# A change to a kernel

A Trainium2 kernel in raw Bass. Each change is traced through the code before it is run; then its result is given, and at the end why.

## The inputs

The reference program's inputs, by name, type and shape:

~~~text
L0_attn_emb: float32 [8, 256, 128]
L0_attn_W1: float32 [128, 128]
L0_attn_W2: float32 [128, 128]
L0_attn_W3: float32 [128, 128]
L0_attn_Wo: float32 [128, 128]
L0_ffn_Wqkv: float32 [6, 128, 3072]
L0_ffn_q_scale: float32 [6, 64]
L0_ffn_k_scale: float32 [6, 64]
L0_ffn_Wo: float32 [6, 1024, 128]
L0_ffn_ln_g: float32 [6, 128]
L0_ffn_ln_b: float32 [6, 128]
L0_ffn_W1: float32 [6, 128, 682]
L0_ffn_b1: float32 [6, 682]
L0_ffn_W2: float32 [6, 341, 128]
L0_ffn_b2: float32 [6, 128]
L0_c: float32 [8, 128]
L0_wmod: float32 [128, 768]
~~~

## The kernel

This version passes the check below. Parts that the changes do not touch are left out, as marked.

~~~python
from contextlib import ExitStack
import concourse.bass as bass
from concourse import mybir
ACT = mybir.ActivationFunctionType
ALU = mybir.AluOpType
AX = mybir.AxisListType
F32 = mybir.dt.float32
BF16 = mybir.dt.bfloat16
F32R = mybir.dt.float32r
P = 128
B, N, E = 8, 256, 128
T = B * N
DEPTH = 6
AH, AD = 8, 16
# ... lines 15 to 17 left out
H, D = 16, 64
INNER = H * D
W = 32
SPAN = 64
U = N // P
HC = H // 2
VD = D + 1
ON = 66
VW = (H // 2) * (D + 1) + 8
HID = 341
HT = [(0, 128), (128, 128), (256, HID - 256)]
SLOTS = DEPTH * B
# ... lines 30 to 34 left out
CREDIT = 8
C_ID, C_MEAN, C_SUM2, C_MASK = 0, 128, 256, 384
C_ROPE = C_MASK + 2 * SPAN
# ... lines 38 to 40 left out
def build(nc, xT, w1s, w2s, w3T, woT, cT, wmod, wqkv, scales, wo, params, w1, w2, consts, out):
    with ExitStack() as ctx:
# ... lines 43 to 48 left out
        mean_w = cst[:, C_MEAN:C_MEAN + P]
# ... lines 50 to 69 left out
        v_sb = sb("v_sb", [P, U, 4, VW])
# ... lines 71 to 75 left out
        rnorm = sb("rnorm", [P, 2 * H])
        rmax = sb("rmax", [P, H])
        rden = sb("rden", [P, H])
# ... lines 79 to 82 left out
        f_y, f_r = f_a1[:, 1, 0:N], f_a1[:, 1, N:2 * N]
        f_sq = f_a2[:, 0:N]
# ... lines 85 to 89 left out
        def take(at, *shape):
            n = 1
            for s in shape:
                n *= s
            assert at + n <= 14 * 1024
            v = arena[:, at:at + n]
            if len(shape) == 2:
                v = v.rearrange("p (a b) -> p a b", a=shape[0])
            elif len(shape) == 3:
                v = v.rearrange("p (a b c) -> p a b c", a=shape[0], b=shape[1])
            return v
        t_cos = take(0, U, 2, INNER)
        t_sin = take(4096, 2, INNER)
        sq = take(6144, 2, INNER)
# ... lines 104 to 110 stand in the diff
        ln_r = take(6144, NC, CH)
        a_h = take(0, T)
        a_q = take(2048, AG, T // 4)
        a_k = take(6144, AG, T // 4)
        a_w1 = take(11264, AG, 2 * AD)
        a_w2 = take(11520, AG, 2 * AD)
        a_w3 = take(11776, E)
        a_wo = take(11904, E)
        a_cT = take(12032, B)
# ... lines 120 to 134 left out
        ps = ctx.enter_context(nc.psum_tensor("ps", [P, 8, 512], F32))
        def pair_of_banks(g):
            return ps[:, 2 * g:2 * g + 2, :]
# ... lines 138 to 144 left out
        a_turned a_pt_ready a_pv a_o_copied a_o_turned a_recip a_o_ready a_out_mm x1_ready h0_ready
        f_shifted f_mean f_centred f_squared f_var f_log f_rstd f_normed f_scaled
        f_high f_split w1_high w1_ready
# ... lines 148 to 155 stand in the diff
            for c in range(NC):
                ready(pe, c)
                pe.matmul(ps[:, c, :], mean_w, src[:, c, :], start=True, stop=True).then_inc(s["ln_mean"], 1)
            for c in range(NC):
                pe.wait_ge(s["ln_squared"], NC * k + c + 1)
                pe.matmul(ps[:, 4 + c, :], mean_w, ln_sq[:, c, :], start=True, stop=True).then_inc(s["ln_var"], 1)
# ... lines 162 to 171 left out
        def ln_scalar(act, k):
# ... lines 173 to 175 left out
            for c in range(NC):
                act.wait_ge(s["ln_var"], NC * k + c + 1)
                act.activation(ln_r[:, c, :], ps[:, 4 + c, :], ACT.Ln, bias=1e-5).then_inc(s["ln_log"], 1)
                act.wait_ge(s["ln_log"], NC * k + c + 1)
                act.activation(ln_r[:, c, :], ln_r[:, c, :], ACT.Exp, scale=-0.5).then_inc(s["ln_rstd"], 1)
        x1_c = x1[:, :].rearrange("p (c t) -> p c t", c=NC)
        credited = """
        f_shifted f_mean f_centred f_squared f_var f_log f_rstd f_normed f_scaled
        f_high f_split w1_high w1_ready
# ... lines 185 to 192 stand in the diff
            return f >> 3
        def of_sequence(h, f, late=0):
            return h[:, bass.ds((f & (B - 1)) * HP + (1 - late), N)]
        def snap(engine, value):
            return value if isinstance(value, int) else engine.snap(value)
        block = ctx.enter_context(nc.Block())
        @block.sync
        def _(sp):
# ... lines 201 to 214 left out
            def load_out(layer):
                sp.wait_ge(s["projected"], CREDIT + B * layer)
# ... lines 217 to 234 left out
            def move_v(pair, m):
# ... lines 236 to 238 left out
                sp.wait_ge(s["v_moved"], moved)
                sp.wait_ge(s["attended"], CREDIT + 2 * n - 2)
                for w in range(4):
                    for c in range(2):
                        lo, hi = max(W * (w - 1), 0), W * (w + 1)
                        sp.dma_start(v_sb[D * c + SPAN - (hi - lo):D * c + SPAN, m, w, 0:H // 2 * VD],
                                     v_nat[lo:hi, c, :, :].rearrange("p h d -> p (h d)"))\
                          .then_inc(s["v_moved"], 16)
            def carry_v(pair):
                moved, done = CREDIT + 16 * (18 * pair + 8), CREDIT + 4 * pair
                sp.wait_ge(s["v_moved"], moved)
                sp.wait_ge(s["attended"], done)
                for c in range(2):
                    sp.dma_start(v_sb[D * c:D * c + W, 1, 0, 0:H // 2 * VD],
                                 v_sb[D * c + W:D * c + SPAN, 0, 3, 0:H // 2 * VD]).then_inc(s["v_moved"], 16)
# ... lines 254 to 278 left out
            for c in range(NC):
                sp.wait_ge(s["final_done"], 2 * c + 2)
                sp.dma_start(out[:, CH * c:CH * c + CH], x1[:, CH * c:CH * c + CH]).then_inc(s["stored"], 16)
            sp.wait_ge(s["stored"], 16 * NC)
        @block.gpsimd
        def _(pool):
            pool.memset(v_sb[:, :, :, :], 1.0).then_inc(s["a_zeroed"], 1)
# ... lines 286 to 299 left out
                pool.wait_ge(s["x_split"], CREDIT + 2 * n + 2)
            def rotate(pair, m, j):
                n = 2 * pair + m
# ... lines 303 to 316 stand in the diff
                                   cst[:, C_ROPE + 4 * D * m:C_ROPE + 4 * D * (m + 1)]
                                   .rearrange("p (k d) -> p k d", k=4), scl[:, :, :], ALU.mult)\
                    .then_inc(s["rope_odd" if m else "rope_even"], B)
            def split_weights(layer, j):
                pool.wait_ge(s["w_high"], CREDIT + 3 * layer + j + 1)
                w = slice(INNER * j, INNER * j + INNER)
# ... lines 323 to 328 left out
            def divide(f):
                pool.wait_ge(s["f_rstd"], CREDIT + f + 1)
                pool.wait_ge(s["f_centred"], CREDIT + f + 1)
                pool.wait_ge(s["f_split"], CREDIT + f)
                pool.tensor_tensor(f_y, f_c, f_r, ALU.mult).then_inc(s["f_normed"], 1)
            def scale_norm(f):
                pool.wait_ge(s["f_normed"], CREDIT + f + 1)
                pool.wait_ge(s["p_n_loaded"], 16 * layer_of(f) + 16)
                pool.sem_inc(s["pool_waited"], 1)
                pool.tensor_scalar(f_y, f_y, par[:, L_G:L_G + 1], par[:, L_B:L_B + 1],
                                   ALU.mult, ALU.add).then_inc(s["f_scaled"], 1)
            def rest(f):
                pool.wait_ge(s["f_high"], CREDIT + f + 1)
                pool.tensor_tensor(f_lo[:, :], f_y, f_hi[:, :].bitcast(F32), ALU.subtract).then_inc(s["f_split"], 1)
            def slot(g, norm=True, ahead=True, more=True, after=None, layer=None):
# ... lines 344 to 350 stand in the diff
                        split_weights(layer, 2)
                    low(g + 1, 1)
                if norm:
                    scale_norm(f)
                if ahead:
# ... lines 356 to 362 stand in the diff
                    if after == 6:
                        split_weights(layer, 1)
                    if more:
# ... lines 366 to 368 left out
                if ahead:
# ... lines 370 to 378 left out
            pool.wait_ge(s["a_v_staged"], 2 * AH)
            pool.memset(v_sb[:, :, :, :], 1.0).then_inc(s["zeroed"], 1)
            low(0, 0)
# ... lines 382 to 388 stand in the diff
            slot(0, norm=False)
            slot(1, norm=False)
            slot(2, after=2, layer=0)
            with pool.Fori(0, DEPTH - 1) as layer:
# ... lines 393 to 409 left out
        def _(pe):
            pe.wait_ge(s["mod_loaded"], 32)
            pe.wait_ge(s["silu_ready"], 1)
            for k in range(6):
                mm = pe.matmul(ps[:, 7, B * k:B * k + B], a_wm[:, E * k:E * k + E], a_sil, start=True, stop=True)
            mm.then_inc(s["mod_mm"], 1)
# ... lines 416 to 422 left out
            for u in range(T // P):
                mm = pe.matmul(ps[:, 4 + u // 4, P * (u % 4):][:, 0:P], a_h[:, P * u:P * u + P], a_w3,
                               start=True, stop=True)
            mm.then_inc(s["a_v_mm"], 1)
            for n, w in enumerate((a_w1, a_w2)):
                for g in range(AG):
# ... lines 429 to 431 left out
                    for j in range(4):
                        mm = pe.matmul(ps[32 * j:32 * j + 32, i % 4, :], w[:, g, :],
                                       a_h[:, CH * j:CH * j + CH], start=True, stop=True)
                    mm.then_inc(s["a_proj"], 1)
# ... lines 436 to 445 left out
            def a_scores(i, k, half):
                pe.wait_ge(s["a_staged"], 2 * i + 2)
                pe.wait_ge(s["a_exped"], CREDIT + 8 * i - 4 + 4 * half)
                for q in range(4):
                    j, c = 2 * half + q % 2, q // 2
                    mm = pe.matmul(ps[:, j, N * c:N * c + N], a_qs[32 * j:32 * j + 32, k, c, :],
                                   a_ks[32 * j:32 * j + 32, k, :], start=True, stop=True,
                                   tile_position=(32 * j, 0))
                mm.then_inc(s["a_scored"], 1)
            def a_turn(i, half):
                pe.wait_ge(s["a_exped"], CREDIT + 8 * i + 4 * half + 4)
                pe.wait_ge(s["a_pt_ready"], CREDIT + 2 * i + half)
                for q in range(4):
                    for kh in range(2):
                        mm = pe.transpose(ps[:, 4 + q // 2, P * (2 * (q % 2) + kh):][:, 0:P],
                                          a_p[:, 4 * half + q, P * kh:P * kh + P], ident)
                mm.then_inc(s["a_turned"], 1)
            def a_attend(i, k):
# ... lines 464 to 467 left out
                for c in range(2):
                    for kh in range(2):
                        for j in range(4):
                            mm = pe.matmul(ps[32 * j:32 * j + 32, 6, P * c:P * c + P], a_vs[:, k, j, kh, :],
                                           a_pt[:, 2 * j + c, kh, :], start=(kh == 0), stop=(kh == 1),
                                           tile_position=(0, 32 * j), skip_group_check=True)
                mm.then_inc(s["a_pv"], 1)
            def a_turn_o(i):
                pe.wait_ge(s["a_o_copied"], i + 1)
                pe.wait_ge(s["a_o_ready"], CREDIT + i)
                for c in range(2):
                    mm = pe.transpose(ps[:, 7, P * c:P * c + P], a_of[:, c, :], ident)
# ... lines 480 to 501 left out
            for b in range(B):
                for c in range(2):
                    mm = pe.matmul(ps[:, b // 2, N * (b % 2) + P * c:][:, 0:P],
                                   a_o[:, b // 2, c, b % 2, :, :].rearrange("p h d -> p (h d)"), a_wo,
                                   start=True, stop=True)
                if b % 2:
                    mm.then_inc(s["a_out_mm"], 1)
# ... lines 509 to 511 left out
            def q(pair, m):
                n = 2 * pair + m
                pe.wait_ge(s["x_split"], CREDIT + 2 * n + 2)
                pe.wait_ge(s["o_copied"], CREDIT + n - 2)
# ... lines 516 to 530 left out
            def project_in(m, j, bank):
# ... lines 532 to 534 left out
                for c in range(2):
                    w = slice(INNER * j + 512 * c, INNER * j + 512 * c + 512)
                    pe.matmul(ps[:, bank + c, :], x_hi[:, m, :], wqkv_lo[:, w], start=False, stop=False)
                    mm = pe.matmul(ps[:, bank + c, :], x_hi[:, m, :], wqkv_hi[:, w], start=False, stop=True)
                return mm
            def turn(bank, c, src):
                width = src.shape[1]
                for t in range(2):
                    r = slice(64 * t, 64 * t + 64)
                    mm = pe.transpose(ps[0:width, bank + t, 64 * c:64 * c + 64], src[r], ident[r, r],
                                      tile_position=(64 * t, 0))
                return mm
            def turn_k(pair, m):
                n = 2 * pair + m
                pe.wait_ge(s["k_scaled"], CREDIT + n + 1)
                if m:
                    pe.wait_ge(s["att_done"], CREDIT + pair)
# ... lines 552 to 558 stand in the diff
                mm.then_inc(s["k_turned"], 1)
# ... lines 560 to 566 stand in the diff
                mm.then_inc(s["q_turned"], 1)
            def scores(pair, m, g):
                n = 2 * pair + m
                if g == 0:
                    pe.wait_ge(s["q_copied"], CREDIT + n + 1)
                    pe.wait_ge(s["k_copied"], CREDIT + n + 1)
                    pe.sem_inc(s["pe_waited"], 1)
# ... lines 574 to 580 left out
                for hh in range(4):
                    for w in range(4):
                        for c in range(2):
                            r = slice(D * c, D * c + D)
                            mm = pe.matmul(ps[W * w:W * w + W, 4 * g + c, SPAN * hh:SPAN * hh + SPAN],
                                           q_t[r, 4 * g + hh, W * w:W * w + W],
                                           k_t[r, 4 * g + hh, P * m + W * w:P * m + W * w + SPAN],
                                           start=False, stop=(hh == 3), skip_group_check=True,
                                           tile_position=(D * c, W * w))
                mm.then_inc(s["scored"], 1)
# ... lines 591 to 628 stand in the diff
                pe.wait_ge(s["centred"], CREDIT + 4 * pair + 5 if not isinstance(pair, int) or pair < SLOTS - 1
                           else CREDIT + 4 * pair + 4)
                for c in range(H // 2):
                    mm = pe.matmul(ps[:, 0, 0:N], wo_sb[:, c, :], o_t[:, c, :], start=(c == 0),
                                   stop=(c == H // 2 - 1), skip_group_check=True)
# ... lines 634 to 645 stand in the diff
                pe.matmul(out, w1_hi[:, k, w], f_lo[:, :], start=False, stop=False, skip_group_check=True)
                return pe.matmul(out, w1_hi[:, k, w], f_hi[:, :], start=False, stop=True, skip_group_check=True)
            def gates_up(f):
                pe.wait_ge(s["f_split"], CREDIT + f + 1)
                pe.wait_ge(s["w1_ready"], CREDIT + f + 1)
                g = f + LAG if not isinstance(f, int) else min(f + LAG, SLOTS - 1)
                pe.wait_ge(s["v_copied"], CREDIT + 2 * g + 2)
                up(ps[:, 7, 0:N], 1, 2).then_inc(s["f_gate_up"], 1)
                pe.wait_ge(s["centred"], CREDIT + 4 * g + 1)
                up(ps[:, 1, 0:N], 1, 0)
                up(ps[:, 1, N:2 * N], 1, 1).then_inc(s["f_gate_up"], 1)
            def values_up(f):
# ... lines 658 to 660 left out
                pe.wait_ge(s["att_done"], CREDIT + (f + LAG if not isinstance(f, int) else min(f + LAG, SLOTS)))
                up(ps[:, 0, 0:N], 0, 2).then_inc(s["f_value_up"], 1)
            def down(f):
                pe.wait_ge(s["f_prod"], CREDIT + 3 * f + 3)
                pe.wait_ge(s["w_2_loaded"], 32 * layer_of(f) + 32)
                for i in range(3):
                    size = HT[i][1]
                    mm = pe.matmul(ps[:, 0, 0:N], w2_sb[0:size, i, :], f_a[0:size, i, :],
                                   start=(i == 0), stop=(i == 2))
                mm.then_inc(s["f_down"], 1)
            def slot(g, out=True, ff=True, ahead=True):
                scores(g, 0, 0)
                scores(g, 0, 1)
                if ahead:
# ... lines 675 to 678 left out
                    project_out(g - 1)
                if ahead:
                    k(g + 1, 0, gates=ff)
# ... lines 682 to 719 stand in the diff
                values_up(f)
                down(f)
            pe.wait_ge(s["zeroed"], 6)
# ... lines 723 to 735 left out
            slot(2, ff=False)
            with pe.Fori(LAG, SLOTS - 1) as g:
                slot(pe.snap(g))
# ... lines 739 to 745 stand in the diff
                last_down(f)
        @block.scalar
        def _(act):
            act.preload_act_table_set("natural_log_exp_and_others")
            act.wait_ge(s["mod_loaded"], 32)
            act.activation(a_sil, a_cT, ACT.Exp, scale=-1.0).then_inc(s["silu_e"], 1)
            act.wait_ge(s["mod_mm"], 1)
            act.activation(mod[:, :, :].rearrange("p k b -> p (k b)"), ps[:, 7, 0:6 * B], ACT.Copy)\
               .then_inc(s["mod_ready"], 1)
            ln_scalar(act, 0)
            def round_weights(layer, j):
# ... lines 757 to 759 left out
                act.activation(wqkv_hi[:, w], wqkv_sb[:, w], ACT.Copy).then_inc(s["w_high"], 1)
# ... lines 761 to 769 left out
            for a in range(4):
                for r in range(4):
                    act.activation(a_v[32 * r:32 * r + 32, :, :, :, 0:AD]
# ... lines 773 to 775 left out
                                   ACT.Copy).then_inc(s["a_v_ready"], 1)
            for g in range(AG):
                act.wait_ge(s["a_summed"], g + 1)
                act.activation(a_k[:, g, :], ps[:, 4 + g % 2, :], ACT.Copy).then_inc(s["a_k_ready"], 1)
            def a_exps(i, half):
                act.wait_ge(s["a_negated"], 2 * i + half + 1)
                act.wait_ge(s["a_turned"], CREDIT + 2 * i - 1 + half)
                for q in range(4):
                    k = 4 * half + q
                    act.activation(a_p[:, k, :], ps[:, 2 * half + q // 2, N * (q % 2):][:, 0:N], ACT.Exp,
                                   bias=a_nmax[:, k:k + 1], scale=AH ** -0.5).then_inc(s["a_exped"], 1)
# ... lines 787 to 814 left out
            def high(pair, m):
# ... lines 816 to 819 left out
                act.activation(x_hi[0:64, m, :], h0[0:64, bass.ds(col + 1, P)], ACT.Copy).then_inc(s["x_high"], 1)
                act.activation(x_hi[64:128, m, :], h0[64:128, bass.ds(col, P)], ACT.Copy).then_inc(s["x_high"], 1)
            def square_of(pair, m, j):
                n = 2 * pair + m
                act.wait_ge(s["roped"], CREDIT + 4 * n + 2 * j + 2)
                act.wait_ge(s["normed"], CREDIT + 2 * n)
                act.activation(sq[:, j, :], pair_of_banks((1, 3)[j]).rearrange("p a b -> p (a b)"),
                               ACT.Square).then_inc(s["squared"], 1)
            def inverse_norms(pair, m):
                n = 2 * pair + m
                act.wait_ge(s["guarded"], CREDIT + n + 1)
                act.activation(norml[:, :], norm2[:, :], ACT.Ln, scale=2.0 ** 24).then_inc(s["logged"], 1)
                act.wait_ge(s["logged"], CREDIT + n + 1)
                act.wait_ge(s["q_scaled"], CREDIT + n)
                act.wait_ge(s["k_scaled"], CREDIT + n)
                act.activation(rnorm[:, :], norml[:, :], ACT.Exp, scale=-0.5, bias=8.317766166719343)\
                   .then_inc(s["inverted"], 1)
            def copy_q(pair, m):
                n = 2 * pair + m
                act.wait_ge(s["q_turned"], CREDIT + n + 1)
                act.wait_ge(s["scored"], CREDIT + 2 * n)
# ... lines 841 to 843 left out
            def copy_k(pair, m):
                n = 2 * pair + m
                act.wait_ge(s["k_turned"], CREDIT + n + 1)
                act.wait_ge(s["scored"], CREDIT + 2 * n)
                src = pair_of_banks(0).rearrange("p t (c k) -> p t c k", c=8)
                act.activation(k_t[:, :, W + P * m:W + P * m + P].rearrange("p c (t k) -> p t c k", t=2), src,
                               ACT.Copy).then_inc(s["k_copied"], 1)
            def copy_v(pair, m):
                act.wait_ge(s["v_proj"], CREDIT + 2 * pair + m + 1)
                act.wait_ge(s["v_moved"], CREDIT + 16 * (18 * pair + 8 * m))
                act.activation(v_nat[:, :, :, 0:D].rearrange("p c h d -> p h c d"),
                               pair_of_banks(3).rearrange("p a (h c d) -> p (a h) c d", h=4, c=2),
                               ACT.Copy).then_inc(s["v_copied"], 1)
            def exps(pair, m, g):
                n = 2 * pair + m
                act.wait_ge(s["centred"], CREDIT + 2 * n + g + 1)
                v = s_sb[:, g, :, :].rearrange("p h k -> p (h k)")
                act.activation(v, v, ACT.Exp).then_inc(s["exped"], 1)
            def copy_p(pair, m):
                n = 2 * pair + m
                act.wait_ge(s["p_turned"], CREDIT + n + 1)
                act.wait_ge(s["attended"], CREDIT + 2 * n)
                act.activation(p_t.rearrange("p c (t k) -> p t c k", t=2),
                               pair_of_banks(2).rearrange("p t (c k) -> p t c k", c=8), ACT.Copy)\
# ... lines 868 to 877 stand in the diff
                act.wait_ge(s["f_centred"], CREDIT + f)
                act.activation(f_x[0:64], of_sequence(h1, f)[0:64], ACT.Copy).then_inc(s["f_shifted"], 1)
                act.activation(f_x[64:128], of_sequence(h1, f, 1)[64:128], ACT.Copy).then_inc(s["f_shifted"], 1)
            def square(f):
                act.wait_ge(s["f_centred"], CREDIT + f + 1)
                act.wait_ge(s["f_var"], CREDIT + f)
                act.activation(f_sq, f_c, ACT.Square).then_inc(s["f_squared"], 1)
# ... lines 885 to 891 stand in the diff
                act.wait_ge(s["f_scaled"], CREDIT + f + 1)
                act.wait_ge(s["f_value_up"], CREDIT + 2 * f)
                act.activation(f_hi[:, :], f_y, ACT.Copy).then_inc(s["f_high"], 1)
            def gates(f):
# ... lines 896 to 898 left out
                for i in (2, 0, 1):
                    size = HT[i][1]
                    if i != 1:
                        act.wait_ge(s["f_gate_up"], CREDIT + 2 * f + (1 if i == 2 else 2))
                    act.activation(f_g[0:size, i, :], ps[0:size, 7 if i == 2 else 1, N * (i % 2):][:, 0:N], ACT.Gelu,
# ... lines 904 to 915 stand in the diff
                if ahead:
                    square_of(g + 1, 0, 0)
                    square_of(g + 1, 0, 1)
# ... lines 919 to 923 left out
                if ahead:
                    copy_v(g + 1, 0)
                    inverse_norms(g + 1, 0)
                exps(g, 1, 0)
                if norm:
                    round_norm(g - 2)
                if after == 6:
                    round_weights(layer, 0)
# ... lines 932 to 952 stand in the diff
                    copy_v(g + 1, 1)
                    inverse_norms(g + 1, 1)
# ... lines 955 to 959 left out
            square_of(0, 0, 0)
            square_of(0, 0, 1)
# ... lines 962 to 995 left out
        def _(dve):
            for name in credited:
                dve.sem_inc(s[name], CREDIT)
            dve.wait_ge(s["silu_e"], 1)
            dve.tensor_scalar(a_sil, a_sil, 1.0, None, ALU.add).then_inc(s["silu_1"], 1)
            dve.wait_ge(s["silu_1"], 1)
            dve.reciprocal(a_sil, a_sil).then_inc(s["silu_r"], 1)
            dve.wait_ge(s["silu_r"], 1)
            dve.tensor_tensor(a_sil, a_sil, a_cT, ALU.mult).then_inc(s["silu_ready"], 1)
# ... lines 1005 to 1102 left out
            def modulate(b):
                dve.wait_ge(s["ln_normed"], NC + b // 2 + 1)
                dve.tensor_scalar(h0[:, HP * b + 1:HP * b + HP], xc[:, N * b:N * b + N], mod[:, 4, b:b + 1],
                                  mod[:, 3, b:b + 1], ALU.mult, ALU.add).then_inc(s["h0_ready"], 1)
            def rope_products(pair, m, j):
# ... lines 1108 to 1111 left out
                dve.wait_ge(s["rope_added"], CREDIT + 2 * n - 1 + j)
                src = pair_of_banks((1, 3)[j])
                tc, ts = rope[:, m, 2 * j, :], rope[:, m, 2 * j + 1, :]
                dve.tensor_tensor(t_cos[:, m, j, :].rearrange("p (h d) -> p h d", h=H),
                                  src.rearrange("p a (h d) -> p (a h) d", h=8),
                                  tc.unsqueeze(1).to_broadcast([P, H, D]), ALU.mult).then_inc(s["roped"], 1)
                dve.tensor_tensor(t_sin[:, j, :].rearrange("p (h s d) -> p h s d", h=H, s=2),
                                  src.rearrange("p a (h s d) -> p (a h) s d", h=8, s=2)[:, :, ::-1, :],
                                  ts.rearrange("p (s d) -> p s d", s=2).unsqueeze(1)
                                  .to_broadcast([P, H, 2, D // 2]), ALU.mult).then_inc(s["roped"], 1)
            def norms(pair, m):
                n = 2 * pair + m
                for j in range(2):
                    dve.wait_ge(s["squared"], CREDIT + 2 * n + 1 + j)
                    dve.wait_ge(s["logged"], CREDIT + n)
                    dve.tensor_reduce(norm2[:, H * j:H * j + H], sq[:, j, :].rearrange("p (h d) -> p h d", h=H),
                                      AX.X, ALU.add).then_inc(s["normed"], 1)
                dve.wait_ge(s["normed"], CREDIT + 2 * n + 2)
                dve.tensor_scalar(norm2[:, :], norm2[:, :], 1e-24, None, ALU.max).then_inc(s["guarded"], 1)
            def centre(pair, m, g):
                n = 2 * pair + m
                dve.wait_ge(s["scored"], CREDIT + 2 * n + g + 1)
                src = pair_of_banks(2 * g)[:, :, 0:4 * SPAN].rearrange("p a (h k) -> p a h k", h=4)
                mx = rmax[:, HC * g:HC * g + HC].rearrange("p (h a) -> p a h", a=2)
                dve.tensor_reduce(mx, src, AX.X, ALU.max)\
                   .then_inc(s["maxed"], 1)
                dve.wait_ge(s["maxed"], CREDIT + 2 * n + g + 1)
# ... lines 1139 to 1156 stand in the diff
                   .then_inc(s["att_done"], 1)
            def subtract_mean(f):
                dve.wait_ge(s["f_mean"], CREDIT + f + 1)
                dve.wait_ge(s["f_normed"], CREDIT + f)
                dve.wait_ge(s["f_squared"], CREDIT + f)
                dve.tensor_tensor(f_c, f_x, ps[:, 1, 0:N], ALU.subtract).then_inc(s["f_centred"], 1)
            def products(f):
                dve.wait_ge(s["f_down"], CREDIT + f)
                dve.wait_ge(s["p_h_loaded"], 16 * layer_of(f) + 16)
                for i in range(3):
# ... lines 1167 to 1171 left out
                    dve.scalar_tensor_tensor(f_a[0:size, i, :], ps[0:size, 0 if i == 2 else 1, N * (i % 2):][:, 0:N],
                                             par[0:size, L_BA + i:L_BA + i + 1], f_g[0:size, i, :],
                                             ALU.add, ALU.mult).then_inc(s["f_prod"], 1)
            def add(f):
                dve.wait_ge(s["f_down"], CREDIT + f + 1)
                dve.wait_ge(s["p_o_loaded"], 16 * layer_of(f) + 16)
                dve.scalar_tensor_tensor(of_sequence(h0, f), ps[:, 0, 0:N], par[:, L_B2:L_B2 + 1],
                                         of_sequence(h1, f), ALU.add, ALU.add).then_inc(s["f_done"], 1)
# ... lines 1180 to 1185 stand in the diff
                if out:
# ... lines 1187 to 1207 stand in the diff
                dve.wait_ge(s["f_done"], CREDIT + SLOTS - B + b + 1)
                dve.scalar_tensor_tensor(x1[:, N * b:N * b + N], h0[:, HP * b + 1:HP * b + HP], gate[:, 1, b:b + 1],
                                         x1[:, N * b:N * b + N], ALU.mult, ALU.add).then_inc(s["final_done"], 1)
# ... lines 1211 to 1234 left out
def constants():
# ... lines 1236 to 1244 left out
    for first in range(2):
        seen = (slot >= place) & (slot <= place + W) & (slot >= W * first * (i % D < W)[:, None])
        at = C_MASK + SPAN * first
# ... lines 1248 to 1254 left out
    scale = (base[None] ** power[:, None]).astype(f)
    cos, sin = np.cos(freqs), np.sin(freqs)
    for m in range(U):
        r = slice(P * m, P * m + P)
        for k, (a, x) in enumerate(((8 * cos * scale, 1), (8 * sin * scale, -1), (cos / scale, 1), (sin / scale, -1))):
            at = C_ROPE + D * (4 * m + k)
# ... lines 1261 to 1264 left out
    both = np.concatenate([np.cos(fr), np.sin(fr) * sign], -1).reshape(AT, AG, 2 * AD)
    c[:, C_ROPE1:] = np.tile(both.transpose(2, 1, 0).reshape(2 * AD, AG * AT), (4, 1))
    return c
def kernel(**inputs):
    import numpy as np
    import concourse.bacc as bacc
    from concourse.bass_utils import run_bass_kernel_spmd
    x = {k: np.asarray(v) for k, v in inputs.items()}
    f = "L0_ffn_"
    def stacked(w):
        w = w.reshape(AG, AD // 2, 2, E)
# ... lines 1276 to 1281 stand in the diff
        "xT": x["L0_attn_emb"].reshape(T, E).T,
        "w1s": stacked(x["L0_attn_W1"]).reshape(E, AG, 2 * AD),
        "w2s": stacked(x["L0_attn_W2"]).reshape(E, AG, 2 * AD),
        "w3T": x["L0_attn_W3"].T,
        "woT": x["L0_attn_Wo"].T.reshape(16, AG, E).transpose(1, 0, 2).reshape(P, E),
        "cT": x["L0_c"].T,
# ... lines 1288 to 1294 stand in the diff
        "w1": x[f + "W1"],
        "w2": x[f + "W2"],
        "consts": constants(),
    }
    arrays = {n: np.ascontiguousarray(a) for n, a in arrays.items()}
# ... lines 1300 to 1302 left out
    out = nc.dram_tensor("out", (E, T), F32, kind="ExternalOutput").ap()
# ... lines 1304 to 1306 left out
~~~

## The check

Each version is built for the chip and then run in the instruction-level simulator with its race detector on. The run must end, and the outputs must be finite and agree with the reference within bounds. A version can fail by a data race, a semaphore race, a deadlock, NaN or inf, wrong values, a read of memory that it has not written, or a refusal by the build. The simulator fills memory that was never written with NaN and refuses most reads of bytes that still belong to an earlier tile.

## Change 1, to the kernel above

~~~diff
--- before.py
+++ after.py
@@ -104,7 +104,6 @@
         q_t = take(8192, H // 2, P)
         s_sb = take(9216, 2, HC, SPAN)
         p_t = take(10240, H // 2, P)
-        o_n = take(11264, INNER)
         o_t = take(12288, H // 2, N)
         ln_xc = take(2048, NC, CH)
         ln_sq = take(4096, NC, CH)
@@ -148,8 +147,8 @@
         f_gate_up f_value_up f_gated f_prod f_down f_done
         w_high wq_ready wk_ready wv_ready rope_even rope_odd x_high x_split q_proj k_proj v_proj squared roped
         normed guarded logged inverted rope_added q_scaled k_scaled q_turned k_turned q_copied k_copied v_copied v_moved
-        scored maxed centred exped p_turned p_copied attended recip o_normed
-        o_turned o_copied projected att_done final_done stored pe_waited pool_waited
+        scored maxed centred exped summed recip p_normed p_turned p_copied attended
+        o_copied projected att_done final_done stored pe_waited pool_waited
         """.split()
         s = {n: sem(n) for n in names}
         def ln_tensor(pe, src, ready, k):
@@ -185,8 +184,8 @@
         f_gate_up f_value_up f_gated f_prod f_down f_done
         w_high wq_ready wk_ready wv_ready rope_even rope_odd x_high x_split q_proj k_proj v_proj squared roped
         normed guarded logged inverted rope_added q_scaled k_scaled q_turned k_turned q_copied k_copied v_copied v_moved
-        scored maxed centred exped p_turned p_copied attended recip o_normed
-        o_turned o_copied projected att_done
+        scored maxed centred exped summed recip p_normed p_turned p_copied attended
+        o_copied projected att_done
         a_scored a_exped a_pt_ready a_o_ready a_pv a_turned
         """.split()
         def layer_of(f):
@@ -303,14 +302,19 @@
                 pool.wait_ge(s["roped"], CREDIT + 4 * n + 2 * j + 2)
                 pool.tensor_tensor(t_cos[:, m, j, :], t_cos[:, m, j, :], t_sin[:, j, :], ALU.add)\
                     .then_inc(s["rope_added"], 1)
-            def scale(pair, m):
+            def scale(pair, m, j):
                 n = 2 * pair + m
                 pool.wait_ge(s["inverted"], CREDIT + n + 1)
-                for j, done in ((0, "q_scaled"), (1, "k_scaled")):
-                    pool.wait_ge(s["rope_added"], CREDIT + 2 * n + j + 1)
-                    x = t_cos[:, m, j, :].rearrange("p (h d) -> p h d", h=H)
-                    pool.tensor_tensor(x, x, rnorm[:, H * j:H * j + H].unsqueeze(2).to_broadcast([P, H, D]),
-                                       ALU.mult).then_inc(s[done], 1)
+                pool.wait_ge(s["rope_added"], CREDIT + 2 * n + j + 1)
+                x = t_cos[:, m, j, :].rearrange("p (h d) -> p h d", h=H)
+                pool.tensor_tensor(x, x, rnorm[:, H * j:H * j + H].unsqueeze(2).to_broadcast([P, H, D]),
+                                   ALU.mult).then_inc(s["k_scaled" if j else "q_scaled"], 1)
+            def normalise(pair, m, g):
+                n = 2 * pair + m
+                pool.wait_ge(s["recip"], CREDIT + 2 * n + g + 1)
+                p = s_sb[:, g, :, :]
+                pool.tensor_tensor(p, p, rden[:, HC * g:HC * g + HC].unsqueeze(2).to_broadcast([P, HC, SPAN]),
+                                   ALU.mult).then_inc(s["p_normed"], 1)
             def table(layer, m):
                 pool.wait_ge(s["w_s_loaded"], 16 * layer + 16)
                 pool.tensor_tensor(rope[:, m, :, :],
@@ -344,7 +348,10 @@
                 f = g - 2
                 if norm:
                     divide(f)
-                scale(g, 1)
+                scale(g, 1, 0)
+                scale(g, 1, 1)
+                normalise(g, 0, 0)
+                normalise(g, 0, 1)
                 if ahead:
                     rotate(g + 1, 0, 0)
                     if after == 7:
@@ -356,7 +363,11 @@
                     rotate(g + 1, 0, 1)
                     if after == 6:
                         table(layer, 0)
-                    scale(g + 1, 0)
+                    scale(g + 1, 0, 0)
+                normalise(g, 1, 0)
+                normalise(g, 1, 1)
+                if ahead:
+                    scale(g + 1, 0, 1)
                     if after == 6:
                         split_weights(layer, 0)
                     rotate(g + 1, 1, 0)
@@ -382,7 +393,8 @@
             low(0, 1)
             rotate(0, 0, 0)
             rotate(0, 0, 1)
-            scale(0, 0)
+            scale(0, 0, 0)
+            scale(0, 0, 1)
             rotate(0, 1, 0)
             low(1, 0)
             rotate(0, 1, 1)
@@ -552,7 +564,7 @@
                     pe.wait_ge(s["f_prod"], CREDIT + 3 * (pair - LAG) + 3)
                 else:
                     pe.wait_ge(s["f_done"], CREDIT + pair - LAG)
-                    pe.wait_ge(s["f_centred"], CREDIT + pair - 1)
+                    pe.wait_ge(s["f_log"], CREDIT + pair - 1)
                 pe.sem_inc(s["pe_waited"], 1)
                 for c in range(H // 2):
                     mm = turn(0, c, t_cos[:, m, 1, P * c:P * c + P])
@@ -560,7 +572,7 @@
             def turn_q(pair, m):
                 n = 2 * pair + m
                 pe.wait_ge(s["q_scaled"], CREDIT + n + 1)
-                pe.wait_ge(s["o_normed"], CREDIT + 2 * n - 1)
+                pe.wait_ge(s["p_copied"], CREDIT + n)
                 pe.sem_inc(s["pe_waited"], 1)
                 for c in range(H // 2):
                     mm = turn(4, c, t_cos[:, m, 0, P * c:P * c + P])
@@ -591,38 +603,30 @@
             def turn_p(pair, m):
                 n = 2 * pair + m
                 pe.wait_ge(s["centred"], CREDIT + 2 * n + 2)
-                pe.wait_ge(s["exped"], CREDIT + 2 * n + 2)
+                pe.wait_ge(s["p_normed"], CREDIT + 2 * n + 2)
                 pe.sem_inc(s["pe_waited"], 1)
                 for h in range(H // 2):
                     mm = turn(4, h, s_sb[:, h // 4, 2 * (h % 4):2 * (h % 4) + 2, :].rearrange("p c k -> p (c k)"))
                 mm.then_inc(s["p_turned"], 1)
-            def attend(pair, m, g, over_q=True):
-                n = 2 * pair + m
-                if g == 0:
-                    pe.wait_ge(s["v_moved"], CREDIT + 16 * (18 * pair + 8 + 10 * m))
-                    pe.wait_ge(s["p_copied"], CREDIT + n + 1)
-                    pe.sem_inc(s["pe_waited"], 1)
-                elif over_q:
+            def attend(pair, m, over_q=True):
+                n = 2 * pair + m
+                pe.wait_ge(s["v_moved"], CREDIT + 16 * (18 * pair + 8 + 10 * m))
+                pe.wait_ge(s["p_copied"], CREDIT + n + 1)
+                if over_q:
                     pe.wait_ge(s["roped"], CREDIT + 4 * n + 10)
                     pe.wait_ge(s["squared"], CREDIT + 2 * n + 5)
-                    pe.sem_inc(s["pe_waited"], 1)
-                for hh in range(4):
-                    for w in range(4):
-                        for c in range(2):
-                            r = slice(D * c, D * c + D)
-                            h = 4 * g + hh
-                            mm = pe.matmul(ps[W * w:W * w + W, 4 - 2 * g + c, ON * hh:ON * hh + ON],
-                                           p_t[r, h, W * w:W * w + W], v_sb[r, m, w, VD * h:VD * h + ON],
-                                           start=True, stop=True, skip_group_check=True,
-                                           tile_position=(D * c, W * w))
-                mm.then_inc(s["attended"], 1)
-            def turn_o(pair, m):
-                n = 2 * pair + m
-                pe.wait_ge(s["o_normed"], CREDIT + 2 * n + 2)
                 pe.sem_inc(s["pe_waited"], 1)
-                for c in range(H // 2):
-                    mm = turn(2, c, o_n[:, P * c:P * c + P])
-                mm.then_inc(s["o_turned"], 1)
+                for g in range(2):
+                    for hh in range(4 * g, 4 * g + 4, 2):
+                        for w in range(4):
+                            for h, c in ((hh, 0), (hh, 1), (hh + 1, 0), (hh + 1, 1)):
+                                r = slice(D * c, D * c + D)
+                                d = D * ((c + h) % 2)
+                                mm = pe.matmul(ps[d:d + D, 2 + g, P * (h % 4) + W * w:P * (h % 4) + W * w + W],
+                                               v_sb[r, m, w, VD * h:VD * h + D], p_t[r, h, W * w:W * w + W],
+                                               start=True, stop=True, skip_group_check=True,
+                                               tile_position=(D * c, d))
+                    mm.then_inc(s["attended"], 1)
             def project_out(pair):
                 pe.wait_ge(s["o_copied"], CREDIT + 2 * pair + 2)
                 pe.wait_ge(s["w_a_loaded"], 16 * layer_of(pair) + 16)
@@ -634,12 +638,12 @@
                 mm.then_inc(s["projected"], 1)
             def mean(f):
                 pe.wait_ge(s["f_shifted"], CREDIT + 2 * f + 2)
+                pe.wait_ge(s["centred"], CREDIT + 4 * f + 7 if not isinstance(f, int) or f < SLOTS - 1
+                           else CREDIT + 4 * f + 4)
                 pe.matmul(ps[:, 1, 0:N], mean_w, f_x, start=True, stop=True).then_inc(s["f_mean"], 1)
             def variance(f):
                 pe.wait_ge(s["f_squared"], CREDIT + f + 1)
-                pe.wait_ge(s["o_normed"], CREDIT + 4 * SLOTS if isinstance(f, int) and f == SLOTS - 1
-                           else CREDIT + 4 * f + 8)
-                pe.matmul(ps[:, 2, 0:N], mean_w, f_sq, start=True, stop=True).then_inc(s["f_var"], 1)
+                pe.matmul(ps[:, 1, 0:N], mean_w, f_sq, start=True, stop=True).then_inc(s["f_var"], 1)
             def up(out, k, i):
                 w = slice(P * i, P * i + P)
                 pe.matmul(out, w1_lo[:, k, w], f_hi[:, :], start=True, stop=False, skip_group_check=True)
@@ -682,38 +686,32 @@
                 turn_p(g, 0)
                 if ff:
                     values_up(g - LAG)
-                attend(g, 0, 0)
-                attend(g, 0, 1, over_q=ahead)
+                attend(g, 0, over_q=ahead)
                 turn_k(g, 1)
                 turn_q(g, 1)
                 if ahead:
                     v(g + 1, 0)
-                turn_o(g, 0)
                 scores(g, 1, 0)
                 scores(g, 1, 1)
                 if ahead:
                     q(g + 1, 1)
+                if out:
+                    mean(g - 1)
+                if ahead:
                     k(g + 1, 1)
-                turn_p(g, 1)
                 if ff:
                     down(g - LAG)
+                turn_p(g, 1)
                 if out:
-                    mean(g - 1)
-                attend(g, 1, 0)
-                attend(g, 1, 1, over_q=ahead)
+                    variance(g - 1)
+                attend(g, 1, over_q=ahead)
                 if ahead:
                     turn_k(g + 1, 0)
                     turn_q(g + 1, 0)
-                if out:
-                    variance(g - 1)
-                if ahead:
                     v(g + 1, 1)
-                if out:
-                    pe.wait_ge(s["f_log"], CREDIT + g)
-                turn_o(g, 1)
             def last_down(f):
                 pe.wait_ge(s["f_gated"], CREDIT + 3 * f)
-                pe.wait_ge(s["f_centred"], CREDIT + SLOTS)
+                pe.wait_ge(s["f_log"], CREDIT + SLOTS)
                 pe.wait_ge(s["f_prod"], CREDIT + 3 * f)
                 gates_up(f)
                 pe.wait_ge(s["f_done"], CREDIT + f)
@@ -739,7 +737,7 @@
             slot(SLOTS - 1, ahead=False)
             pe.wait_ge(s["f_done"], CREDIT + SLOTS - LAG)
             project_out(SLOTS - 1)
-            pe.wait_ge(s["f_centred"], CREDIT + SLOTS - 1)
+            pe.wait_ge(s["f_log"], CREDIT + SLOTS - 1)
             mean(SLOTS - 1)
             variance(SLOTS - 1)
             for f in range(SLOTS - LAG, SLOTS):
@@ -868,10 +866,10 @@
                    .then_inc(s["p_copied"], 1)
             def copy_o(pair, m):
                 n = 2 * pair + m
-                act.wait_ge(s["o_turned"], CREDIT + n + 1)
+                act.wait_ge(s["attended"], CREDIT + 2 * n + 2)
                 act.wait_ge(s["projected"], CREDIT + pair)
-                act.activation(o_t[:, :, P * m:P * m + P].rearrange("p c (t k) -> p t c k", t=2),
-                               pair_of_banks(1).rearrange("p t (c k) -> p t c k", c=8), ACT.Copy)\
+                act.activation(o_t[:, :, P * m:P * m + P],
+                               pair_of_banks(1).rearrange("p t (c k) -> p (t c) k", c=4), ACT.Copy)\
                    .then_inc(s["o_copied"], 1)
             def shift(f):
                 act.wait_ge(s["att_done"], CREDIT + f + 1)
@@ -885,7 +883,7 @@
             def inverse_deviation(f):
                 act.wait_ge(s["f_var"], CREDIT + f + 1)
                 act.wait_ge(s["f_normed"], CREDIT + f)
-                act.activation(f_r, ps[:, 2, 0:N], ACT.Ln, bias=1e-5).then_inc(s["f_log"], 1)
+                act.activation(f_r, ps[:, 1, 0:N], ACT.Ln, bias=1e-5).then_inc(s["f_log"], 1)
                 act.wait_ge(s["f_log"], CREDIT + f + 1)
                 act.activation(f_r, f_r, ACT.Exp, scale=-0.5).then_inc(s["f_rstd"], 1)
             def round_norm(f):
@@ -904,12 +902,12 @@
                                    bias=par[0:size, L_BG + i:L_BG + i + 1]).then_inc(s["f_gated"], 1)
                 act.preload_act_table_set("natural_log_exp_and_others")
             def slot(g, ff=True, norm=True, out=True, ahead=True, more=True, after=None, layer=None):
+                exps(g, 0, 0)
+                exps(g, 0, 1)
                 if ff:
                     gates(g - LAG)
-                exps(g, 0, 0)
                 if after == 7:
                     round_weights(layer, 2)
-                exps(g, 0, 1)
                 if ahead:
                     high(g + 1, 1)
                 copy_p(g, 0)
@@ -932,21 +930,20 @@
                 if after == 2:
                     round_up(layer)
                 exps(g, 1, 1)
+                if out:
+                    square(g - 1)
                 if more:
                     high(g + 2, 0)
+                if ahead:
+                    square_of(g + 1, 1, 0)
                 copy_p(g, 1)
                 if after == 6:
                     round_weights(layer, 1)
-                if ahead:
-                    square_of(g + 1, 1, 0)
                 if out:
-                    square(g - 1)
+                    inverse_deviation(g - 1)
                 if ahead:
                     square_of(g + 1, 1, 1)
                     copy_k(g + 1, 0)
-                if out:
-                    inverse_deviation(g - 1)
-                if ahead:
                     copy_q(g + 1, 0)
                 copy_o(g, 1)
                 if ahead:
@@ -1139,18 +1136,14 @@
                 dve.wait_ge(s["p_turned"], CREDIT + n)
                 dve.tensor_tensor(s_sb[:, g, :, :].rearrange("p (h a) k -> p a h k", a=2), src,
                                   mx.unsqueeze(3).to_broadcast([P, 2, 4, SPAN]), ALU.subtract).then_inc(s["centred"], 1)
-            def normalise(pair, m, g):
-                n = 2 * pair + m
-                dve.wait_ge(s["attended"], CREDIT + 2 * n + g + 1)
-                o = pair_of_banks(2 - g)[:, :, 0:4 * ON].rearrange("p a (h k) -> p a h k", h=4)
-                rd = rden[:, HC * g:HC * g + HC].rearrange("p (a h) -> p a h", a=2)
-                dve.reciprocal(rd, o[:, :, :, D]).then_inc(s["recip"], 1)
-                dve.wait_ge(s["recip"], CREDIT + 2 * n + g + 1)
-                dve.wait_ge(s["o_turned"], CREDIT + n)
-                dve.tensor_tensor(o_n[:, HC * D * g:HC * D * (g + 1)]
-                                  .rearrange("p (h a d) -> p a h d", a=2, h=4), o[:, :, :, 0:D],
-                                  rd.unsqueeze(3).to_broadcast([P, 2, 4, D]), ALU.mult)\
-                   .then_inc(s["o_normed"], 1)
+            def sums(pair, m, g):
+                n = 2 * pair + m
+                dve.wait_ge(s["exped"], CREDIT + 2 * n + g + 1)
+                dve.wait_ge(s["p_normed"], CREDIT + 2 * n + g - 1)
+                rd = rden[:, HC * g:HC * g + HC]
+                dve.tensor_reduce(rd, s_sb[:, g, :, :], AX.X, ALU.add).then_inc(s["summed"], 1)
+                dve.wait_ge(s["summed"], CREDIT + 2 * n + g + 1)
+                dve.reciprocal(rd, rd).then_inc(s["recip"], 1)
             def residual(pair):
                 dve.wait_ge(s["projected"], CREDIT + pair + 1)
                 dve.tensor_tensor(of_sequence(h1, pair), ps[:, 0, 0:N], of_sequence(h0, pair), ALU.add)\
@@ -1180,6 +1173,8 @@
             def slot(g, out=True, ff=True, ahead=True):
                 centre(g, 0, 0)
                 centre(g, 0, 1)
+                sums(g, 0, 0)
+                sums(g, 0, 1)
                 if ahead:
                     rope_products(g + 1, 0, 0)
                     rope_products(g + 1, 0, 1)
@@ -1187,21 +1182,19 @@
                     residual(g - 1)
                 if ff:
                     products(g - LAG)
-                normalise(g, 0, 0)
-                normalise(g, 0, 1)
                 if ahead:
                     norms(g + 1, 0)
                 centre(g, 1, 0)
                 centre(g, 1, 1)
+                sums(g, 1, 0)
+                if out:
+                    subtract_mean(g - 1)
+                sums(g, 1, 1)
                 if ahead:
                     rope_products(g + 1, 1, 0)
                     rope_products(g + 1, 1, 1)
                 if ff:
                     add(g - LAG)
-                if out:
-                    subtract_mean(g - 1)
-                normalise(g, 1, 0)
-                normalise(g, 1, 1)
                 if ahead:
                     norms(g + 1, 1)
             def final(b):
@@ -1276,6 +1269,9 @@
         return np.stack([w, w[:, :, ::-1]], 1).reshape(AG * 2 * AD, E).T
     def tiles(b):
         return np.pad(b, ((0, 0), (0, 3 * P - HID))).reshape(DEPTH, 3, P).transpose(0, 2, 1)
+    def halves_swapped(w):
+        w = w.reshape(DEPTH, H // 2, 2, D, E)
+        return np.stack([w[:, c, ::-1] if c % 2 else w[:, c] for c in range(H // 2)], 1).reshape(DEPTH, INNER, E)
     q, k = x[f + "q_scale"], x[f + "k_scale"]
     b1 = x[f + "b1"]
     arrays = {
@@ -1288,7 +1284,7 @@
         "wmod": x["L0_wmod"],
         "wqkv": x[f + "Wqkv"],
         "scales": np.stack([q, np.roll(q, D // 2, 1), k, np.roll(k, D // 2, 1)], 1),
-        "wo": x[f + "Wo"],
+        "wo": halves_swapped(x[f + "Wo"]),
         "params": np.concatenate([x[f + "ln_g"][:, :, None], x[f + "ln_b"][:, :, None], x[f + "b2"][:, :, None],
                                   x[f + "b2"][:, :, None],
                                   tiles(b1[:, :HID]), tiles(b1[:, HID:])], 2),
~~~

### Trace

1. The hunks, in order.
- `o_n` (arena 11264..12287) is dropped.
- Semaphores: `summed`, `p_normed` are added; `o_normed`, `o_turned` are removed, in `names` and in `credited`.
- Pool: `scale` is split per j; a new `normalise` multiplies `s_sb` by `rden`; the slot order changes.
- PE: `turn_k` waits `f_log` rather than `f_centred`; `turn_q` waits `p_copied`; `turn_p` waits `p_normed`; `attend` writes transposed outputs to banks 2 and 3; `turn_o` is gone; `mean` and `variance` both use bank 1.
- ACT: `copy_o` reads banks 2, 3 on `attended`; Ln reads bank 1; the slot order changes.
- DVE: `sums` replaces `normalise`.
- Host: `wo` has the halves of odd chunks swapped.

2. Layout of `attend`. For head index h (chunk) and c, the output is partitions d = 64·((c+h)%2), bank 2+g, columns 128·(h%4)+32w. `v_sb[r, m, w, VD*h : VD*h+64]` is K=64 by M=64; `p_t[r, h, 32w..]` is K=64 by N=32. The output is [64, 32], and `tile_position=(64c, d)` agrees with the start partitions. For h=0: c=0 goes to rows 0-63, c=1 to 64-127. For h=1: c=0 goes to 64-127, c=1 to 0-63. So odd chunks are swapped, and `halves_swapped` swaps axis 2 for odd c. `copy_o` reads `(t c) k` with t the bank and c=4, so chunk 4t+c matches h. The layout closes.

3. Do row tiles collide in one bank? The page on PSUM says two TensorE writes from different row tiles must not hit the same bank × quadrant at once. Per w the order is (row 0,d 0), (row 64,d 64), then (hh+1: row 0,d 64), (row 64,d 0). Items 2 and 3 are row tile 64 then row tile 0 in columns 64-127 of the same bank. The third shares row group 0 with the first and column group 64 with the second. The array cells (0,64) are distinct from (64,64), so the second and third could overlap on silicon. The old code put c in separate banks (`4-2g+c`), which avoided this. `turn` likewise uses `bank + t` by row. The old `scores` also uses `4*g+c`. Items 1 and 2 run in different quadrants, which is allowed; items 2 and 3 form the pair in question. Whether the simulator's checker models concurrency between row tiles is not shown; matmuls start and complete in program order by the Trainium skill's TensorE page, yet overlap at about 4 ns. This is a standing risk.

4. The flags: each matmul has `start=True`, so the whole bank × written quadrants loses its bits, but nothing accumulates across instructions, so data stay. This closes.

5. Semaphore `attended`: two increments per (pair, m), as before. `move_v` waits CREDIT+2n-2, `carry_v` CREDIT+4·pair, `copy_p` CREDIT+2n, `copy_o` CREDIT+2n+2: all n calls complete. Consistent.

6. Sums. `exped` 2n+g+1 follows the Exp for (n,g). `sums` reduces `s_sb[:, g]` [P, 8, 64] to `rden` [P, 8]. Does the order h match? `centre` writes `(h a) k`, and `normalise` broadcasts `rden` on the same axis, so it does. The wait `p_normed >= CREDIT+2n+g-1` requires 2(n-1)+g+1 earlier increments, meaning the previous use of `rden[g]`; that closes WAR. The reciprocal in place waits `summed`. Pool's wait on `recip` orders it after `sums`; `exped` reached through DVE's wait covers the Exp. Values: masked scores give Exp 0 and the sum holds at least a max of 1. `v_sb`'s ones column is no longer read.

7. `s_sb` WAR: `centre` for the next n waits `p_turned >= CREDIT+n`, after `turn_p` read both halves, after `p_normed`. `copy_p` clears at `p_turned`. Closed.

8. `turn_q` writes banks 4,5 (`turn(4,...)`). Earlier users: `turn_p` in banks 4,5 read by `copy_p`; `p_copied >= CREDIT+n` means all n previous copies. `centre` g=1 reads banks 4,5: `turn_p` waited `centred` 2n+2. Old attend g=0 used banks 4,5, no longer. Closed.

9. Banks 2, 3 in `attend`: `over_q` waits `roped` CREDIT+4n+10 and `squared` 2n+5. For (pair,0), n=2p, the next is n+2 : `rope_products(p+1,0,j)` raises `roped` to 4(n+2)+2 = 4n+10 after j=0 (bank pair 1), and `squared` 2(n+2)+1 = 2n+5. So q in banks 2,3 was consumed. V and K: `pair_of_banks(3)` is 6,7, k also there. When `ahead` is false no new q is in 2,3. Next q (g+1,1) into 2,3 waits `o_copied >= CREDIT+n-2`, n=2g+3, that is 2g+1 copies, which is `copy_o(g,0)`. Good. For q(g+1,0), n=2g+2, 2g copies, covering slot g-1. Good. Bank 2 as variance output is gone.

10. Bank 1, `mean(g-1)`. Wait: `centred >= 4f+7`, f=g-1, = 4g+3, which is `centre(g,1,0)`, the reader of banks 0,1 scores. Gelu gates and `products` read bank 1 earlier: `mean` follows `scores(g,1,0)` on PE, which had to order them for its own write of bank 1. `turn_k(g,1)` waits `f_prod` and `copy_k`'s read precedes scores via `k_copied`. `variance` overwrites bank 1 after `f_squared`, which follows `f_centred`, the reader of the mean. Then `turn_k(g+1,0)` waits `f_log >= CREDIT+pair-1` = g, that is f=g-1 logged. Good. Bank 0: `down` writes it after `mean`; it writes after scores (g,1,0) were read? `mean` waits `centred` 4g+3 first, in out slots; ff slots have g≥3 so out holds. `add` gates via `f_done`.

11. Deadlock walk, second half. PE: scores(g,1), q(g+1,1), mean, k(g+1,1), down, turn_p, variance, attend, turn_k, turn_q, v(g+1,1). DVE: centre(1,0), centre(1,1), sums(1,0), subtract_mean, sums(1,1), rope_products(g+1,1,·), add, norms. `mean` needs `f_shifted` by ACT `shift(g-1)`, in a left-out line of ACT's slot; it needs `att_done`, DVE `residual(g-1)`, in the first half. ACT: exps(1,0), exps(1,1), square, high, square_of(g+1,1,0), copy_p, inverse_deviation. `square` waits `subtract_mean`, which follows sums(1,0), which needs exps(1,0): fine. `square_of(g+1,1,0)` needs `rope_products(g+1,1,0)`, behind `sums(1,1)`, exps(1,1): fine. `copy_p` needs turn_p, needing Pool's normalise(g,1,·).

12. Pool order: scale(g,1,0), scale(g,1,1), normalise(g,0,·), rotate(g+1,0,0), ..., rotate(g+1,0,1), scale(g+1,0,0), normalise(g,1,·), scale(g+1,0,1). `scale(g,1,·)` needs `inverted` for (g,1), done in the prior slot. `scale(g+1,0,0)` needs `inverse_norms(g+1,0)`, before `exps(g,1,0)` on ACT, needing `norms(g+1,0)` before centre(g,1). Is `copy_v(g+1,0)` cyclic? It needs v(g+1,0), emitted before scores(g,1). `copy_p(g,0)` needs normalise(g,0), with only `scale(g,1)` in front. `rope_products(g+1,0)` needs q(g+1,0) and k(g+1,0), before turn_p. No cycle found. First half on ACT: exps precede `gates`; PE's gates_up for `k(g+1,0, gates=ff)` waits `centred`, so no loop.

13. `inverse_norms` overwrites `rnorm` after `q_scaled`,`k_scaled` ≥ CREDIT+n. For (g+1,1) it needs `scale(g+1,0,1)`, after normalise(g,1), needing exps(g,1): earlier on ACT. Fine. Semaphore writers: apart from DVE's `CREDIT` at the start, `q_scaled`/`k_scaled` and `p_normed` are Pool only.

14. Does `normalise` in place on Pool satisfy its operands? `s_sb`, `rden` are SBUF F32. `subtract_mean` reads one PSUM operand. `f_r` Ln overwrites after `f_normed`. `a_w1` and related head-stage views overlapped `o_n`, and dropping it adds no write.

15. Forecast: synchronization closes throughout. The riskiest new access is the bank shared by row tiles in `attend`, where (64,64) is followed by (0,64). They are PE instructions in one in-order queue and disjoint columns; whether the race detector takes queue order there is not printed. With no wrong layout or cycle found, a pass is the likelier result, with a PSUM conflict as the main alternative.

Verdict before the run: it passes the check (chance of passing: 71 in 100).

### Result

The version failed with a data race.

~~~text
PsumBankConflict: PSUM bank conflict (core 0): PE WRITE(ps) and the earlier PE WRITE(ps) both use PSUM bank 2, partitions 64-95, and nothing orders them: the earlier instruction is PE instruction #968 and engine PE is only synchronized with PE instructions through #966. PSUM collision: two Tensor Engine matmuls from different row tiles (stationary operands at SBUF partitions 64 and 0, tiling mode 64x64) write the same PSUM bank quadrant (partitions 64-127 and 64-127) without ordering. The PE array runs different row tiles of one tiling mode concurrently; on trn2 this is NRT error 1004 (PSUM_COLLISION) at 4 or more fp32 columns per matmul and silently wrong sums at 1-2 columns.
Prior Instruction I-2679 :  PE Matmult out=[dt.float32@ps_set+263168:[[4096, 64], [1, 32]]] in=[dt.float32@arena_set+927744:[[14336, 64], [1, 32]], dt.float32@v_sb_set+270336:[[4224, 64], [1, 64]]] start_tensor_calc=True stop_tensor_calc=True tile_size=(64, 64) tile_position=(64, 64) 
Current Instruction I-2680 :  PE Matmult out=[dt.float32@ps_set+263296:[[4096, 64], [1, 32]]] in=[dt.float32@arena_set+10368:[[14336, 64], [1, 32]], dt.float32@v_sb_set+65:[[4224, 64], [1, 64]]] start_tensor_calc=True stop_tensor_calc=True tile_size=(64, 64) tile_position=(0, 64) 
~~~

## Trying a fix

Step 3 found this: PE #968 (row tile 64) and I-2680 (row tile 0) both write bank 2, partitions 64-127, because `d` alternates with `h`. Fixing `d` by `c` separates the row tiles by quadrant in both banks; `halves_swapped` then has to go.

~~~diff
--- before.py
+++ after.py
@@ -622,5 +622,5 @@
                             for h, c in ((hh, 0), (hh, 1), (hh + 1, 0), (hh + 1, 1)):
                                 r = slice(D * c, D * c + D)
-                                d = D * ((c + h) % 2)
+                                d = D * c
                                 mm = pe.matmul(ps[d:d + D, 2 + g, P * (h % 4) + W * w:P * (h % 4) + W * w + W],
                                                v_sb[r, m, w, VD * h:VD * h + D], p_t[r, h, W * w:W * w + W],
@@ -1270,7 +1270,4 @@
     def tiles(b):
         return np.pad(b, ((0, 0), (0, 3 * P - HID))).reshape(DEPTH, 3, P).transpose(0, 2, 1)
-    def halves_swapped(w):
-        w = w.reshape(DEPTH, H // 2, 2, D, E)
-        return np.stack([w[:, c, ::-1] if c % 2 else w[:, c] for c in range(H // 2)], 1).reshape(DEPTH, INNER, E)
     q, k = x[f + "q_scale"], x[f + "k_scale"]
     b1 = x[f + "b1"]
@@ -1285,5 +1282,5 @@
         "wqkv": x[f + "Wqkv"],
         "scales": np.stack([q, np.roll(q, D // 2, 1), k, np.roll(k, D // 2, 1)], 1),
-        "wo": halves_swapped(x[f + "Wo"]),
+        "wo": x[f + "Wo"],
         "params": np.concatenate([x[f + "ln_g"][:, :, None], x[f + "ln_b"][:, :, None], x[f + "b2"][:, :, None],
                                   x[f + "b2"][:, :, None],
~~~

Row tile 0 now writes only partitions 0-63 of banks 2 and 3, row tile 64 only 64-127, so no bank quadrant is shared. Every element that `copy_o` reads is still written, and chunk `h` has its halves in the plain order of `Wo`. Counts and space are unchanged. The remaining risk is a fault hidden so far, such as `subtract_mean` and `square` moved ahead of `down` while views of `f_a1` and `f_a2` are live; a pass is likelier. Chance of passing: 72 in 100.

The patched version passed the check.

The run confirms the cause: the conflict is gone and the check passes, though the patched version was not run on a chip. The patch cures the fault without added waits. It gives up the alternation of `d`: `attend` now uses two of its four 64x64 tile positions, and the host swap goes. Bank `2 + c` with an alternating `d`, column blocks at `P * (h // 2)` and a matching order of `wo` would keep all four. The try's risk about `f_a1` and `f_a2` rested on left-out lines.

## Why change 1 failed

The Trainium skill's PSUM page decides the case: different row tiles may not access one bank at the same time, and software has to synchronize them. It measures the collision per bank and quadrant, so disjoint columns do not help, and in-order completion is not synchronization. Before the change, the bank `4 - 2 * g + c` gave each row tile its own bank. The patched version still puts both row tiles into banks 2 and 3, in different quadrants, so it rests on the measured form of the rule, by bank and quadrant; a bank for each row tile meets the wording by bank too.

A chip would be harmed too: each matmul writes 32 fp32 columns, and the page measures error 1004 at 4 or more.

The trace in hindsight. Step 3 found the pair and noted that the old code avoided it, but left it as "a standing risk". Step 15 still forecast a pass, citing "one in-order queue and disjoint columns" while saying that whether the race detector takes queue order was not printed. That gave both weight as protection, against the PSUM page that step 3 had just cited. Its "synchronization closes throughout" is false: nothing orders the two row tiles' writes in `attend`. The printed `turn` (`bank + t`) and `scores` (`4 * g + c`) keep one bank per row tile, which showed the rule at work.

Step 3's "columns 64-127" are columns of the array, which means partitions 64-127 of PSUM. It also named one pair alone: item 4 (row 64, d 0) shares its bank and partitions 0-63 with item 1 (row 0, d 0) of the same and of the next `w`, again with no wait. The patched version separates these as well. The old `attend` wrote both row tiles to the same partitions, `ps[W * w:W * w + W, ...]`, so its separate banks were what protected it.

Step 2's layout check holds for the failing version. Step 12's "with only `scale(g,1)` in front" leaves out `divide(f)`, which Pool's `slot` issues first under `if norm`; its waits concern f = g-2 and earlier, and the patched version keeps it there. Step 6's "`v_sb`'s ones column is no longer read" holds for `attend` only: `carry_v` still copies columns `0:H // 2 * VD` out of `v_sb`, the ones included. Step 5's "all n calls complete" does not fit `copy_o`, which waits for n + 1 calls, or `move_v`, whose count is n - 1 calls. Neither slip bears on the failure.

To carry over. When a change moves the outputs of row-tiled matmuls, list the row tile, bank and output quadrants of the matmuls that have no wait between them; writes from two different row tiles of one tiling mode into one bank and quadrant can then collide, whatever their columns or queue order.
